# A change to a kernel

A Trainium2 kernel in raw Bass. Each change is traced through the code before it is run; then its result is given, and at the end why.

## The reference

~~~python
import numpy as np
import jax
import jax.numpy as jnp
def _softmax(x, axis=-1):
    return jax.nn.softmax(x, axis=axis)
def _gelu(x):
    return jax.nn.gelu(x, approximate=True)
def _silu(x):
    return jax.nn.silu(x)
def _sigmoid(x):
    return jax.nn.sigmoid(x)
def _layernorm(x, axis=-1, eps=1e-5):
    m = jnp.mean(x, axis=axis, keepdims=True)
    v = jnp.var(x, axis=axis, keepdims=True)
    return (x - m) / jnp.sqrt(v + eps)
def _scatter_add(tgt, idx, src, axis=0):
    return tgt.at[idx].add(src)
def _segment_sum(src, seg, n):
    return jax.ops.segment_sum(src, seg, n)
kernel_name = 'mk_adj_preln_d1_adj_128_10e8f1'
def setup_inputs(seed: int = 0):
    np.random.seed(seed)
    _w = jnp.asarray
    def _rec_inputs():
        import jax
        import jax.numpy as jnp
        _gk = jax.random.key(seed)
        x = -0.000929 + 1 * jax.random.normal(jax.random.fold_in(_gk, 1), (8192, 128), jnp.float32)
        _a = jax.random.bernoulli(jax.random.fold_in(_gk, 2), 0.000488281, (8192, 8192))
        adj = _a.astype(jnp.int32)
        return x, adj
    x, adj = _rec_inputs()
    def _L0_gnn_setup():
        import jax, jax.numpy as jnp
        import numpy as np
        NEG_INF = -9000000000000000.0
        ALPHA = 0.2
        key = jax.random.key(seed)
        k1, k2, k3, k4 = jax.random.split(key, 4)
        N, F_in, F_out = (8192, 128, 128)
        x = jax.random.normal(k1, (N, F_in), dtype=jnp.float32)
        adj = jax.random.randint(k2, (N, N), 0, 2, dtype=jnp.int32)
        W = jax.random.normal(k3, (F_in, F_out), dtype=jnp.float32) * (1.0 / np.sqrt(F_in))
        a = jax.random.normal(k4, (2 * F_out, 1), dtype=jnp.float32) * (1.0 / np.sqrt(2 * F_out))
        return {'x': x, 'adj': adj, 'W': W, 'a': a}
    _L0_gnn_all = _L0_gnn_setup()
    _L0_gnn_in = {k: v for k, v in _L0_gnn_all.items() if k in ('W', 'a', )}
    del _L0_gnn_all
    return {
        "x": x,
        "adj": adj,
        "L0_gnn_W": _L0_gnn_in["W"],
        "L0_gnn_a": _L0_gnn_in["a"],
    }
def reference(x, adj, L0_gnn_W, L0_gnn_a):
    import jax
    import jax.numpy as jnp
    def _L0_gnn_ref(x, adj, W, a):
        import jax, jax.numpy as jnp
        import numpy as np
        NEG_INF = -9000000000000000.0
        ALPHA = 0.2
        h = x @ W
        F_out = h.shape[1]
        a_src = a[:F_out, 0]
        a_dst = a[F_out:, 0]
        s_src = h @ a_src
        s_dst = h @ a_dst
        e = jax.nn.leaky_relu(s_src[:, None] + s_dst[None, :], negative_slope=ALPHA)
        e = jnp.where(adj > 0, e, jnp.float32(NEG_INF))
        attention = jax.nn.softmax(e, axis=1)
        h_prime = attention @ h
        return h_prime
    h = jnp.maximum(_layernorm(x, axis=-1), 0.0)
    x = x + _L0_gnn_ref(h, adj, L0_gnn_W, L0_gnn_a)
    return x
_drawn_inputs = setup_inputs
def setup_inputs(seed=0):
    import zlib
    import numpy as np
    out = dict(_drawn_inputs(seed))
    spreads = {}
    factors = {}
    for name, (base, spread) in spreads.items():
        noise = np.random.default_rng([zlib.crc32(name.encode()), seed]).standard_normal(out[name].shape)
        drawn = base * np.exp(spread * noise) if base else spread * noise
        out[name] = jnp.asarray(drawn.astype(out[name].dtype))
    for name, factor in factors.items():
        out[name] = (out[name] * factor).astype(out[name].dtype)
    return out
~~~

## The kernel

This version passes the check below. Parts that the changes do not touch are left out, as marked.

~~~python
import concourse.bass as bass
from concourse import mybir
from contextlib import ExitStack
P = 128
N = 8192
F = 128
TILES = N // P
QUARTER = TILES // 4
STAT_GROUPS = [(0, 8), (8, 16), (16, 32), (32, 48), (48, 64)]
FOUR = 4
FOURS = TILES // FOUR
BATCH = 2
BATCHES = TILES // BATCH
EARLY_MASKS = (3, 4)
VECTOR_MASKS = {3: (2, 3), 4: (4, 5)}
FIRST_DONE = len(EARLY_MASKS) + sum(len(units) for units in VECTOR_MASKS.values())
BUFS = 4
LOGITS_LAG = 2
SUM_LAG = 3
COUNT_LAG = 1
RECORD_LAG = 2
SUMS_LAG = 4
GROUP_ENDS = (9, 19, 31)
GROUPS = len(GROUP_ENDS)
GROUP_STARTS = (0, 10, 20)
LAST = BATCHES - 1
BY_TILE = (30, 31)
SCALED = (29, 30)
SCALED_BANK = 1
WORD_BANKS = ((6, 7), (0, 4))
BIT_COLS = 512
BITS = N // BIT_COLS
PARTS = 4
UNITS = BATCH * PARTS
PART = N // PARTS
PART_BITS = BITS // PARTS
STORE_RUNS = ((0, 5), (5, 10), (10, 14), (14, 15))
SLOTS = 8
OWN = 6
SHARED = SLOTS - OWN
COLUMNS = 2 * OWN + SHARED
WIDE = 16
ROW = F + 2
S_COL, D_COL = F, F + 1
MORE = WIDE - SLOTS
REC = MORE + 4
REC_S, REC_NODE, REC_ONE = MORE, MORE + 1, MORE + 2
SUMS = F + 2
EPS = 1e-5
ALPHA = 0.2
MASKED = 9e15
EXP_BIAS = 127 * BIT_COLS
MEAN_KEY = EXP_BIAS - 1
MAGIC = 0x5F3759DF
NEWTON_STEPS = 3
SKIP = 100000.0
class Count:
    def __init__(self, sem, credit=0):
        self.sem, self.base, self.n, self.total = sem, credit, 0, credit
    def add(self, ins):
        ins.then_inc(self.sem, 1)
        self.n += 1
        return self.value()
    def value(self):
        return self.base + self.n
    def enter(self, i, per):
        self.total += self.n
        self.base, self.n, self.per = i * per + self.total, 0, per
    def leave(self, times):
        assert self.n == self.per, f"{self.n} signals in the loop's body, not {self.per}"
        self.total += times * self.per
        self.base, self.n = self.total, 0
def gat_kernel(nc, x, adj, W, a, out):
    f32, bf16 = mybir.dt.float32, mybir.dt.bfloat16
    i32, u32 = mybir.dt.int32, mybir.dt.uint32
    ALU, ACT, AX = mybir.AluOpType, mybir.ActivationFunctionType, mybir.AxisListType
    table = nc.dram_tensor("table", (1 + N, ROW), f32).ap()
    mean_place, node_rows = table[0:1, :], table[1:1 + N, :]
    ctx = ExitStack()
    with ctx:
        def sb(name, shape, dt):
            return ctx.enter_context(nc.sbuf_tensor(name, shape, dt))
        def sem(name):
            return ctx.enter_context(nc.semaphore(name))
        adj_buf = sb("adj_buf", [P, UNITS, PART], i32)
        mask_buf = sb("mask_buf", [P, UNITS, PART], bf16)
        gathered = sb("gathered", [P, BUFS, BATCH * SLOTS * ROW], f32)
        g_cols = [gathered[:, buf, :].rearrange("p (k n) -> p k n", n=ROW) for buf in range(BUFS)]
# ... lines 89 to 92 left out
        normed, relu_t = [work[:, 0], work[:, 1]], [work[:, 2], work[:, 3]]
        scaled = work[:, :, :, :].rearrange("p a b f -> p (a b) f")
        e_blk, p_t = normed[0], relu_t[0]
        h_blk = x_all[:, 0:FOUR, :]
# ... lines 97 to 105 left out
        ident = sb("ident", [P, P], f32)
        ones = sb("ones", [P, P], f32)
        ones_b = sb("ones_b", [P, P], bf16)
        before = sb("before", [P, P], bf16)
# ... lines 110 to 137 left out
        both = sb("both", [P, SHARED], f32)
# ... lines 139 to 156 left out
        weight = sb("weight", [P, BATCH, SLOTS], f32)
        weight_s = sb("weight_s", [P, len(SCALED), BATCH, SLOTS], f32)
        r4 = sb("r4", [P, BATCH], f32)
        w_rec = sb("w_rec", [P, REC], f32)
# ... lines 161 to 177 left out
        banks = ctx.enter_context(nc.psum_tensor("banks", [P, 8, 512], f32))
        sums_banks = (5, 1, 5)
        dve_step = sem("dve_step")
        x_loaded = [sem(f"x_loaded{k}") for k in range(len(STAT_GROUPS))]
        w_loaded, iotas, const_made = sem("w_loaded"), sem("iotas"), sem("const_made")
        w_transposed, w_copied, wa_made, w_ready = sem("w_transposed"), sem("w_copied"), sem("wa_made"), sem("w_ready")
        rstd_ready, normed_act, normed_pool, transposed = (
            sem("rstd_ready"), sem("normed_act"), sem("normed_pool"), sem("transposed"))
        relu_ready, projected, rows_ready, sd_ready = sem("relu_ready"), sem("projected"), sem("rows_ready"), sem("sd_ready")
        rows_stored = [sem(f"rows_stored{k}") for k in range(4)]
        r_summed, mean_ready, mean_taken, mean_stored = (
            sem("r_summed"), sem("mean_ready"), sem("mean_taken"), sem("mean_stored"))
        adj_loaded = [sem(f"adj_loaded{k}") for k in range(UNITS // 2)]
        mask_ready, part_packed, words_read = sem("mask_ready"), sem("part_packed"), sem("words_read")
        index_ready = sem("index_ready")
        gathers_done = [sem(f"gathers_done{k}") for k in range(BUFS)]
        end_gathers_done = [sem(f"end_gathers_done{b}") for b in range(BATCH)]
        out_stored = [sem(f"out_stored{g}") for g in range(GROUPS)]
        logits_ready, exp_ready, out_ready = sem("logits_ready"), sem("exp_ready"), sem("out_ready")
        wide_flagged, prefix_ready, one_hot_ready, records_added = (
            sem("wide_flagged"), sem("prefix_ready"), sem("one_hot_ready"), sem("records_added"))
        sums_added, sums_closed = sem("sums_added"), sem("sums_closed")
        records_closed, records_read = sem("records_closed"), sem("records_read")
        w_index_ready, w_gathers, w_logits, w_exp, w_out_ready, w_stored = (
            sem("w_index_ready"), sem("w_gathers"), sem("w_logits"), sem("w_exp"), sem("w_out_ready"), sem("w_stored"))
        weights_ready, row_scaled, row_added = sem("weights_ready"), sem("row_scaled"), sem("row_added")
        unfit_ready, unfit_summed, verdict = sem("unfit_ready"), sem("unfit_summed"), sem("verdict")
        dn_diag, dn_bcast, dn_adj, dn_x, dn_h, dn_out = (
            sem("dn_diag"), sem("dn_bcast"), sem("dn_adj"), sem("dn_x"), sem("dn_h"), sem("dn_out"))
        dn_row, dn_step, dn_sum = sem("dn_row"), sem("dn_step"), sem("dn_sum")
        keys_made, a_loaded = sem("keys_made"), sem("a_loaded")
        dn_max, dn_exp, dn_blk, dn_tr, dn_pt, dn_mm, dn_o = (
            sem("dn_max"), sem("dn_exp"), sem("dn_blk"), sem("dn_tr"), sem("dn_pt"), sem("dn_mm"), sem("dn_o"))
        def rows_of(dram, t, tiles):
            q, c = t // FOUR, t % FOUR
            return dram[q * FOUR * P:(q + 1) * FOUR * P, :].rearrange("(p c) n -> p c n", c=FOUR)[:, c:c + tiles, :]
        def tile_of(buffer, t):
            return buffer[:, bass.ds(t, 1), :].rearrange("p a f -> p (a f)")
        def group_of(i):
            return sum(1 for end in GROUP_ENDS if i > end)
        stores_in = [16 * (sum(1 for lo, _ in STORE_RUNS if group_of(lo * FOUR // BATCH) == g)
                           + (1 + BATCH if end == LAST else 0)) for g, end in enumerate(GROUP_ENDS)]
        def indexed(i, parts=BATCH):
            return i + sum(1 for j in BY_TILE if j < i) + (parts - 1 if i in BY_TILE else 0) + 1
        block = ctx.enter_context(nc.Block())
        @block.sync
        def _(sp):
            for k, (lo, hi) in enumerate(STAT_GROUPS):
                sp.dma_start(x_all[:, lo:hi, :].rearrange("p (q c) f -> p q (c f)", c=FOUR), x[lo * P:hi * P, :].rearrange("(q p c) f -> p q (c f)", p=P, c=FOUR)
                             ).then_inc(x_loaded[k], 16)
            def load_two(i, u):
                source = rows_of(adj, i * BATCH + u // PARTS, 1)[:, 0, u % PARTS * PART:(u % PARTS + 2) * PART]
                sp.dma_start(adj_buf[:, u:u + 2, :].rearrange("p u n -> p (u n)"), source).then_inc(adj_loaded[u // 2], 16)
            def load_batch(i):
                for u in range(0, UNITS, 2):
                    sp.wait_ge(mask_ready, (i - 1) * UNITS + u + 2)
                    load_two(i, u)
            def store_fours(lo, hi, group):
                sp.wait_ge(out_ready, hi * FOUR // BATCH)
                sp.dma_start(out[lo * FOUR * P:hi * FOUR * P, :].rearrange("(q p c) f -> p q (c f)", p=P, c=FOUR),
                             x_all[:, lo * FOUR:hi * FOUR, :].rearrange("p (q c) f -> p q (c f)", c=FOUR)
                             ).then_inc(out_stored[group], 16)
            def store_tiles(t, tiles, ready, group):
                sp.wait_ge(out_ready, ready)
                sp.dma_start(rows_of(out, t, tiles), x_all[:, t:t + tiles, :]).then_inc(out_stored[group], 16)
            for u in range(0, UNITS, 2):
                load_two(0, u)
            for i in range(1, BATCHES):
                load_batch(i)
            for lo, hi in STORE_RUNS:
                store_fours(lo, hi, group_of(lo * FOUR // BATCH))
            store_tiles((LAST - 1) * BATCH, BATCH, LAST, group_of(LAST))
            for b in range(BATCH):
                store_tiles(LAST * BATCH + b, 1, BATCHES + b, group_of(LAST))
            for g in range(GROUPS):
                sp.wait_ge(out_stored[g], stores_in[g])
            sp.wait_ge(w_stored, 16 * GROUPS)
            sp.wait_ge(verdict, 1)
            unfit_nodes = sp.value_load(unfit_n[0:1, 0:1], min_val=0, max_val=N)
            with sp.If(unfit_nodes > 0):
                sp.nop().then_inc(dn_out, 16)
                with sp.Fori(0, TILES) as t:
                    sp.wait_ge(dn_o, t + 1)
                    sp.dma_start(dense_adj, adj[bass.ts(t, P), :]).then_inc(dn_adj, 16)
                    sp.dma_start(x_row, x[bass.ts(t, P), :]).then_inc(dn_x, 16)
                    sp.dma_start(sd_row, node_rows[bass.ts(t, P), S_COL:ROW]).then_inc(dn_x, 16)
                    with sp.Fori(0, TILES // 4) as j:
                        sp.wait_ge(dn_mm, t * (TILES // 4) + j + 1)
                        sp.dma_start(h_blk, node_rows[bass.ts(j, 4 * P), 0:F].rearrange("(b p) f -> p b f", p=P)).then_inc(dn_h, 16)
                    sp.wait_ge(dn_o, t + 2)
                    sp.dma_start(out[bass.ts(t, P), :], o_row).then_inc(dn_out, 16)
                sp.wait_ge(dn_out, 16 * (TILES + 1))
        @block.gpsimd
        def _(pool):
# ... lines 272 to 277 left out
            def normalize(g, par):
                pool.wait_ge(rstd_ready, g + 1)
                if not among_first_two(g):
                    pool.wait_ge(transposed, g - 1)
                for b in (2, 3):
                    t = g * FOUR + b
                    ins = nc.gpsimd.tensor_scalar(normed[par][:, b], x_all[:, t, :], mv_all[:, t, 0:1], rstd[:, t:t + 1],
                                                  ALU.subtract, ALU.mult)
                ins.then_inc(normed_pool, 1)
# ... lines 287 to 296 left out
            def gather(buf, lo, hi, done_sem):
                for k in range(lo, hi):
                    nc.gpsimd.indirect_dma_start(
                        g_cols[buf][:, k, :], None, table, bass.IndirectOffsetOnAxis(index[:, buf, k:k + 1], 0),
                        bounds_check=N, oob_is_err=False).then_inc(done_sem, 16)
            def gather_batch(i):
                buf = i % BUFS
                if i >= BUFS:
                    pool.wait_ge(out_ready, i - BUFS + 1)
                if i == LAST:
                    pool.wait_ge(index_ready, indexed(i, 1))
# ... lines 308 to 311 left out
                elif i in BY_TILE:
# ... lines 313 to 315 left out
                    gather(buf, OWN, COLUMNS, gathers_done[buf])
                else:
                    pool.wait_ge(index_ready, indexed(i))
                    gather(buf, 0, COLUMNS, gathers_done[buf])
            def wide_gather(g):
                pool.wait_ge(w_index_ready, g + 1)
                for k in range(MORE):
                    nc.gpsimd.indirect_dma_start(
                        w_gathered[:, k, :], None, table, bass.IndirectOffsetOnAxis(w_index[:, g, k:k + 1], 0),
                        bounds_check=N, oob_is_err=False).then_inc(w_gathers, 16)
                nc.gpsimd.indirect_dma_start(
                    w_x[:, g, :], None, x, bass.IndirectOffsetOnAxis(w_index[:, g, MORE:MORE + 1], 0),
                    bounds_check=N - 1, oob_is_err=False).then_inc(w_gathers, 16)
            def wide_store(g):
                pool.wait_ge(out_stored[g], stores_in[g])
                pool.wait_ge(w_out_ready, g + 1)
                nc.gpsimd.indirect_dma_start(
                    out, bass.IndirectOffsetOnAxis(w_index[:, g, MORE:MORE + 1], 0), w_x[:, g, :], None,
                    bounds_check=N - 1, oob_is_err=False).then_inc(w_stored, 16)
            for i in range(BATCHES):
                gather_batch(i)
                for g in range(GROUPS - 1):
# ... lines 338 to 343 left out
        def _(act):
# ... lines 345 to 351 left out
            def normalize(g, par):
                act.wait_ge(rstd_ready, g + 1)
                if not among_first_two(g):
                    act.wait_ge(transposed, g - 1)
                for b in (0, 1):
                    t = g * FOUR + b
                    ins = nc.scalar.activation(normed[par][:, b], tile_of(x_all, t), ACT.Identity,
                                               bias=nbias[:, bass.ds(t, 1)], scale=rstd[:, bass.ds(t, 1)])
                ins.then_inc(normed_act, 1)
            def relu_rows(g, par):
                act.wait_ge(transposed, g + 1)
                if not among_first_two(g):
                    act.wait_ge(projected, g - 1)
                nc.scalar.activation(relu_t[par].rearrange("p b f -> p (b f)"), banks[:, par, :], ACT.Relu,
                                     accum_out=r_sums[:, bass.ds(g, 1)]).then_inc(relu_ready, 1)
            def take_rows(g, par):
                act.wait_ge(projected, g + 1)
                nc.scalar.copy(rows_all[:, bass.ds(g * FOUR, FOUR), :].rearrange("p (u w) n -> p u (w n)", u=2),
                               banks[:, 2 + 2 * par:4 + 2 * par, 0:2 * ROW]).then_inc(rows_ready, 1)
            def project(g, par, first=False, last=False):
                if not last:
                    normalize(g + 1, 1 - par)
                relu_rows(g, par)
                if not first:
                    take_rows(g - 1, 1 - par)
            def store_rows(k):
                act.wait_ge(rows_ready, (k + 1) * (FOURS // 4))
                act.dma_start(node_rows[k * QUARTER * P:(k + 1) * QUARTER * P, :].rearrange("(q p c) n -> p q (c n)", p=P, c=FOUR),
                              rows_all[:, k * QUARTER:(k + 1) * QUARTER, :].rearrange("p (q c) n -> p q (c n)", c=FOUR)
                              ).then_inc(rows_stored[k], 16)
            def mask(i, u):
                act.wait_ge(adj_loaded[u // 2], 16 * (i + 1))
                if i > 0:
                    act.wait_ge(part_packed, (i - 1) * UNITS + u + 1)
                nc.scalar.activation(mask_buf[:, u], adj_buf[:, u], ACT.Sign, bias=minus_half[:]).then_inc(mask_ready, 1)
            normalize(0, 0)
            for g in range(FOURS):
                project(g, g % 2, first=(g == 0), last=(g == FOURS - 1))
                if g in EARLY_MASKS:
                    mask(0, EARLY_MASKS.index(g))
                if g in (5, 9, 13):
                    store_rows(g // 4 - 1)
            take_rows(FOURS - 1, 1)
            store_rows(3)
            def softmax(i):
                act.wait_ge(logits_ready, i + 1)
                nc.scalar.activation(prob[:, i % 2], e2[:, i % 2], ACT.Exp).then_inc(exp_ready, 1)
            def softmax_tile(i, b):
                act.wait_ge(logits_ready, i + 1 + b)
                nc.scalar.activation(prob[:, i % 2, b], e2[:, i % 2, b], ACT.Exp).then_inc(exp_ready, 1)
            def wide_softmax(g):
                act.wait_ge(w_logits, g + 1)
                nc.scalar.activation(w_prob[:], w_score[:], ACT.Exp, bias=w_m[:, 0:1]).then_inc(w_exp, 1)
            act.wait_ge(mask_ready, FIRST_DONE)
            for i in range(BATCHES):
                for u in range(FIRST_DONE if i == 0 else 0, UNITS):
                    mask(i, u)
                    if u == 2 and i >= SUM_LAG:
                        softmax(i - SUM_LAG)
                    for g in range(GROUPS - 1):
                        if u == 5 and i == GROUP_ENDS[g] + 7:
                            wide_softmax(g)
                    if u == 6 and i == LAST:
                        softmax(LAST - 2)
            def scale(j):
                act.wait_ge(weights_ready, j + 1)
                for b in range(BATCH):
                    for k in range(SLOTS):
                        n = b * SLOTS + k
                        if j > 0:
                            act.wait_ge(row_added, (j - 1) * BATCH * SLOTS + n + 1)
                        nc.scalar.activation(scaled[:, n], g_view[SCALED[j] % BUFS][b][:, k, 0:F], ACT.Identity,
                                             bias=zeros[:, 0:1], scale=weight_s[:, j, b, k:k + 1]).then_inc(row_scaled, 1)
            scale(0)
            softmax(LAST - 1)
            scale(1)
            for b in range(BATCH):
                softmax_tile(LAST, b)
            wide_softmax(GROUPS - 1)
            act.wait_ge(verdict, 1)
            unfit_nodes = act.value_load(unfit_n[0:1, 0:1], min_val=0, max_val=N)
            with act.If(unfit_nodes > 0):
                act.nop().then_inc(dn_pt, 1)
                with act.Fori(0, TILES) as t:
                    act.wait_ge(dn_max, t + 1)
                    nc.scalar.activation(dense_e, dense_e, ACT.Exp, bias=cols[:, 0:1], accum_out=cols[:, 1:2]
                                         ).then_inc(dn_exp, 1)
                    act.wait_ge(dn_exp, t + 1)
                    with act.Fori(0, TILES // 4) as j:
                        act.wait_ge(dn_tr, t * (TILES // 4) + j + 1)
                        nc.scalar.copy(e_blk, dense_e[:, bass.ds(j * (4 * P), 4 * P)].rearrange("p (b f) -> p b f", b=4)
# ... lines 443 to 447 left out
        def _(dve):
            done = Count(dve_step)
            def settled():
                dve.wait_ge(dve_step, done.value())
# ... lines 452 to 461 left out
            dve.wait_ge(iotas, 6)
            v.tensor_scalar(ident[:], diff, 0.0, None, ALU.is_equal)
            v.tensor_scalar(before[:], diff, 0.0, None, ALU.is_gt)
            done.add(v.tensor_copy(column_1[:], column))
# ... lines 466 to 496 left out
            def masks(units):
                for u in units:
                    dve.wait_ge(adj_loaded[u // 2], 16)
                    done.add(v.tensor_scalar(mask_buf[:, u], adj_buf[:, u], 0.0, 2.0, ALU.is_gt, ALU.mult))
                dve.wait_ge(mask_ready, units[0])
                for u in units:
                    settled()
                    v.tensor_scalar(mask_buf[:, u], mask_buf[:, u], 1.0, None, ALU.subtract).then_inc(mask_ready, 1)
# ... lines 505 to 530 left out
            def find_words(i, b):
                bank = banks[:, WORD_BANKS[i % 2][b]]
                dve.wait_ge(part_packed, i * UNITS + PARTS * (b + 1))
                done.add(v.max(words[:, b, 0:8], bank))
                settled()
                v.match_replace(rest[:, b], words[:, b, 0:8], bank, -float(1 << BITS)).then_inc(words_read, 1)
                dve.wait_ge(words_read, i * BATCH + b + 1)
                done.add(v.max(words[:, b, 8:16], rest[:, b]))
                settled()
            def decode(i, lo=0, hi=BATCH, beside=()):
                B, par = slice(lo, hi), i % BUFS
                beside = iter(beside)
# ... lines 543 to 618 left out
                settled()
                for _ in beside:
                    done.add(v.memset(fence[:], 0.0))
                    settled()
            def make_records(i):
                ring = i % BUFS
                if i >= BUFS:
                    dve.wait_ge(records_added, i - BUFS + 1)
                last_two = slice(WIDE - SHARED, WIDE)
                v.tensor_tensor(ninth[:, 1:2], top[:, 1, SLOTS:SLOTS + 1], moved[:, 0:1], ALU.max)
                v.tensor_copy(ninth[:, 0:1], top[:, 0, SLOTS:SLOTS + 1])
                v.tensor_copy(rec[:, ring, 0, 0:MORE], top[:, 0, SLOTS:])
                v.tensor_copy(rec[:, ring, 1, 0:MORE - SHARED], top[:, 1, SLOTS:WIDE - SHARED])
                v.tensor_tensor(rec[:, ring, 1, MORE - SHARED:MORE], top[:, 1, last_two], moved[:], ALU.max)
                v.scalar_tensor_tensor(unfit[:, 4], top[:, 1, last_two], float(EXP_BIAS), both[:], ALU.is_ge, ALU.mult)
                v.tensor_copy(rec[:, ring, :, REC_S], sd_all[:, i * BATCH:(i + 1) * BATCH, 0])
                done.add(v.tensor_scalar(rec[:, ring, :, REC_NODE], node0[:], float(i // 2 * FOUR * P + i % 2 * BATCH), None, ALU.add))
                settled()
                v.tensor_scalar(is_wide[:, ring], ninth[:], float(EXP_BIAS), None, ALU.is_ge).then_inc(wide_flagged, 1)
                done.add(v.tensor_tensor(unfit_all[:], unfit_all[:], unfit[:], ALU.max))
            def place_wide(i):
                par = i % BUFS
                dve.wait_ge(wide_flagged, i + 1)
                dve.wait_ge(prefix_ready, i + 1)
                v.scalar_tensor_tensor(pos[:], banks[:, 2, 0:BATCH], wide_base[:, 0:1], is_wide[:, par], ALU.add, ALU.mult)
                yield
                v.tensor_tensor(wide_base[:], wide_base[:], banks[:, 2, BATCH:BATCH + 1], ALU.add)
                v.tensor_scalar(unfit[:, 3], pos[:], float(P), None, ALU.subtract)
                if i >= BUFS:
                    dve.wait_ge(sums_added, i - BUFS + 1)
                for b in range(BATCH):
                    ins = v.tensor_scalar(one_hot[:, par, b], column_1[:], pos[:, b:b + 1], None, ALU.is_equal)
                ins.then_inc(one_hot_ready, 1)
                yield
                if i in GROUP_ENDS:
                    v.memset(wide_base[:], 1.0)
                    yield
            def logits(i, lo=0, hi=BATCH):
                par, B, two = i % BUFS, slice(lo, hi), i % 2
                if i == LAST:
                    dve.wait_ge(end_gathers_done[0], 16 * SLOTS)
                    if hi == BATCH:
                        dve.wait_ge(end_gathers_done[1], 16 * OWN)
                else:
                    dve.wait_ge(gathers_done[par], 16 * COLUMNS * (i // BUFS + 1))
                for b in range(lo, hi):
                    v.tensor_scalar(e[:, b], g_view[par][b][:, :, D_COL], sd_all[:, i * BATCH + b, 0:1], None, ALU.add)
                yield
                v.scalar_tensor_tensor(e2[:, two, B], e[:, B], ALPHA, e[:, B], ALU.mult, ALU.max)
                yield
                v.tensor_tensor(e[:, B], e2[:, two, B], masked[:, par, B], ALU.add)
                yield
                v.tensor_reduce(max_sum[:, par, B, 0], e[:, B], AX.X, ALU.max)
                yield
                v.tensor_tensor(e2[:, two, B], e[:, B], max_sum[:, par, B, 0:1].to_broadcast([P, hi - lo, SLOTS]), ALU.subtract
                                ).then_inc(logits_ready, 1)
                yield
            def scaled_weights(j):
                i, two = SCALED[j], SCALED[j] % 2
                sums = max_sum[:, i % BUFS, :, 1]
                dve.wait_ge(exp_ready, i + 1)
                v.tensor_reduce(sums, prob[:, two], AX.X, ALU.add)
                yield
                v.reciprocal(r4[:], sums)
                yield
                v.tensor_tensor(weight_s[:, j], prob[:, two], r4[:].unsqueeze(2).to_broadcast([P, BATCH, SLOTS]), ALU.mult
                                ).then_inc(weights_ready, 1)
                yield
            def take_added(j):
                at = j * BATCH * F
                rows = x_all[:, SCALED[j] * BATCH:(SCALED[j] + 1) * BATCH, :].rearrange("p b f -> p (b f)")
                dve.wait_ge(row_added, (j + 1) * BATCH * SLOTS)
                v.tensor_tensor(rows, rows, banks[:, SCALED_BANK, at:at + BATCH * F], ALU.add).then_inc(out_ready, 1)
            def chained(one, other):
                yield from one
                yield from other
            def alone(steps):
                for _ in steps:
                    done.add(v.memset(fence[:], 0.0))
                    settled()
            def weighted_sum(i, lo=0, hi=BATCH, beside=()):
                par, B, two = i % BUFS, slice(lo, hi), i % 2
                beside = iter(beside)
                dve.wait_ge(exp_ready, i + 1 + (lo if i == LAST else 0))
                l4 = max_sum[:, par, B, 1]
                next(beside, None)
                done.add(v.tensor_reduce(l4, prob[:, two, B], AX.X, ALU.add))
                settled()
                next(beside, None)
                done.add(v.reciprocal(r4[:, B], l4))
                settled()
                next(beside, None)
                done.add(v.tensor_tensor(weight[:, B], prob[:, two, B], r4[:, B].unsqueeze(2).to_broadcast([P, hi - lo, SLOTS]), ALU.mult))
                at = [x_all[:, i * BATCH + b, :] for b in range(BATCH)]
                for k in range(SLOTS):
                    settled()
                    next(beside, None)
                    for b in range(lo, hi):
                        ins = v.scalar_tensor_tensor(at[b], g_view[par][b][:, k, 0:F], weight[:, b, k:k + 1], at[b],
                                                     ALU.mult, ALU.add)
                    if k < SLOTS - 1:
                        done.add(ins)
                ins.then_inc(out_ready, 1)
            def wide_index(g):
                dve.wait_ge(records_closed, g + 1)
# ... lines 724 to 779 left out
            def wide_steps(i):
                for g in range(GROUPS - 1):
                    if i == GROUP_ENDS[g] + 2:
                        wide_index(g)
                    if i == GROUP_ENDS[g] + 6:
                        wide_logits(g)
                    if i == GROUP_ENDS[g] + 7:
                        wide_sum(g)
            for i in range(LAST):
                find_words(i, 0)
                if i in BY_TILE:
                    decode(i, 0, 1)
                if i >= SUM_LAG:
                    weighted_sum(i - SUM_LAG, beside=logits(i - LOGITS_LAG))
                elif i >= LOGITS_LAG:
                    alone(logits(i - LOGITS_LAG))
                find_words(i, 1)
                decode(i, 1 if i in BY_TILE else 0, BATCH, beside=place_wide(i - COUNT_LAG) if i >= COUNT_LAG else ())
                make_records(i)
                wide_steps(i)
            find_words(LAST, 0)
            decode(LAST, 0, 1)
            weighted_sum(LAST - 3, beside=chained(logits(LAST - 2), scaled_weights(0)))
            find_words(LAST, 1)
            decode(LAST, 1, BATCH, beside=place_wide(LAST - 1))
            make_records(LAST)
            alone(logits(LAST - 1))
            alone(place_wide(LAST))
            alone(scaled_weights(1))
            done.add(v.tensor_tensor(unfit_all[:], unfit_all[:], unfit[:], ALU.max))
            settled()
            done.add(v.tensor_reduce(unfit_top[:], unfit_all[:], AX.XY, ALU.max))
            settled()
            v.tensor_scalar(unfit_top[:], unfit_top[:], 0.0, None, ALU.is_gt).then_inc(unfit_ready, 1)
            wide_index(GROUPS - 1)
            dve.wait_ge(unfit_summed, 1)
            v.tensor_copy(unfit_n[:], banks[:, 2, 8:9]).then_inc(verdict, 1)
            take_added(0)
            alone(logits(LAST, 0, 1))
            take_added(1)
            weighted_sum(LAST, 0, 1)
            alone(logits(LAST, 1, BATCH))
            weighted_sum(LAST, 1, BATCH)
            wide_logits(GROUPS - 1)
            wide_sum(GROUPS - 1)
            dve.wait_ge(verdict, 1)
            unfit_nodes = dve.value_load(unfit_n[0:1, 0:1], min_val=0, max_val=N)
            with dve.If(unfit_nodes > 0):
                dve.nop().then_inc(dn_row, 1)
                dve.nop().then_inc(dn_o, 1)
                dve.nop().then_inc(dn_step, 1)
                with dve.Fori(0, FOURS) as q:
                    for c in range(FOUR):
                        dve.wait_ge(dn_bcast, q * FOUR + (c + 1))
                        v.tensor_scalar(d_diag, ident[:], sd_all[:, q * FOUR + c, 1:2], None, ALU.mult).then_inc(dn_diag, 1)
                        dve.wait_ge(dn_bcast, q * FOUR + (c + 2))
                        v.tensor_copy(dense_d[:, bass.ds(q * (FOUR * P), FOUR * P)].rearrange("p (n c) -> p n c", c=FOUR)[:, :, c],
# ... lines 837 to 842 left out
                    def dense_settled():
                        dve.wait_ge(dn_step, dense.value())
# ... lines 845 to 867 left out
        def _(pe):
            mm = nc.tensor.matmul
            pe.wait_ge(const_made, 1)
            pe.wait_ge(w_loaded, 16)
            nc.tensor.transpose(banks[:, 6, 0:P], w_ext[:, 0:F], ident[:]).then_inc(w_transposed, 1)
            pe.wait_ge(w_copied, 1)
            pe.wait_ge(a_loaded, 32)
            mm(banks[:, 7, 0:2], w_t, a_sb[:], start=True, stop=True).then_inc(wa_made, 1)
            pe.wait_ge(w_ready, 1)
            def transpose_rows(g, par):
                pe.wait_ge(normed_act, g + 1)
                pe.wait_ge(normed_pool, g + 1)
                if not among_first_two(g):
                    pe.wait_ge(relu_ready, g - 1)
                for b in range(FOUR):
                    ins = nc.tensor.transpose(banks[:, par, b * P:(b + 1) * P], normed[par][:, b], ident[:])
                ins.then_inc(transposed, 1)
            def project(g, par):
                pe.wait_ge(relu_ready, g + 1)
                if not among_first_two(g):
                    pe.wait_ge(rows_ready, g - 1)
                for b in range(FOUR):
                    at = b % 2 * ROW
                    ins = mm(banks[:, 2 + 2 * par + b // 2, at:at + ROW], relu_t[par][:, b], w_ext[:], start=True, stop=True)
                ins.then_inc(projected, 1)
            def project_pair(q, last=False):
                transpose_rows(2 * q + 1, 1)
                project(2 * q, 0)
                if not last:
                    transpose_rows(2 * q + 2, 0)
                project(2 * q + 1, 1)
# ... lines 899 to 901 left out
            pe.wait_ge(r_summed, 1)
            mm(banks[:, 0, 0:F], r_sum_cols[:], w_ext[:, 0:F], start=True, stop=True).then_inc(mean_ready, 1)
            pe.wait_ge(rows_ready, FOURS)
            pe.wait_ge(keys_made, 1)
            def pack(i, u):
                b, h = u // PARTS, u % PARTS
                bank = banks[:, WORD_BANKS[i % 2][b]]
                pe.wait_ge(mask_ready, i * UNITS + u + 1)
                if h == 0:
                    if i >= 2:
                        pe.wait_ge(words_read, (i - 2) * BATCH + b + 1)
                    if i == 1:
                        pe.wait_ge(mean_taken, 1)
                    mm(bank, ones_b[0:3, :], key_rows[0:3, :], start=True, stop=False)
                for c in range(PART_BITS):
                    ins = mm(bank, bit_ident[:, h * PART_BITS + c], mask_buf[:, u, c * BIT_COLS:(c + 1) * BIT_COLS],
                             start=False, stop=(h == PARTS - 1 and c == PART_BITS - 1))
                ins.then_inc(part_packed, 1)
            def count_wide(i):
                wide = is_wide[:, i % BUFS]
                pe.wait_ge(wide_flagged, i + 1)
                if i > 0:
                    pe.wait_ge(one_hot_ready, i)
                for b in range(BATCH):
                    mm(banks[:, 2, b:b + 1], before[:], wide[:, b:b + 1], start=True, stop=(b == 0))
                    for c in range(b):
                        mm(banks[:, 2, b:b + 1], ones_b[:], wide[:, c:c + 1], start=False, stop=(c == b - 1))
                for b in range(BATCH):
                    ins = mm(banks[:, 2, BATCH:BATCH + 1], ones_b[:], wide[:, b:b + 1], start=(b == 0), stop=(b == BATCH - 1))
                ins.then_inc(prefix_ready, 1)
            def add_records(i):
                if i in GROUP_STARTS:
                    if i > 0:
                        pe.wait_ge(records_read, group_of(i))
                    add_zeros(records, start=True, stop=False)
                pe.wait_ge(one_hot_ready, i + 1)
                for b in range(BATCH):
                    ins = mm(banks[:, 3, 0:REC], one_hot[:, i % BUFS, b], rec[:, i % BUFS, b], start=False, stop=False)
                ins.then_inc(records_added, 1)
                if i in GROUP_ENDS:
                    add_zeros(records, start=False, stop=True).then_inc(records_closed, 1)
            def add_sums(i):
                group = group_of(i)
                if i in GROUP_STARTS:
                    if sums_banks[group] in sums_banks[:group]:
                        pe.wait_ge(w_out_ready, sums_banks.index(sums_banks[group]) + 1)
                    add_zeros(sums[group], start=True, stop=False)
                pe.wait_ge(out_ready, i + 1 + (BATCH - 1 if i == LAST else 0))
                bank = sums_banks[group]
                for b in range(BATCH):
                    mm(banks[:, bank, 0:F], one_hot[:, i % BUFS, b], x_all[:, i * BATCH + b, :], start=False, stop=False)
                    ins = mm(banks[:, bank, F:SUMS], one_hot[:, i % BUFS, b], max_sum[:, i % BUFS, b], start=False, stop=False)
                ins.then_inc(sums_added, 1)
                if i in GROUP_ENDS:
                    add_zeros(sums[group], start=False, stop=True).then_inc(sums_closed, 1)
            def add_zeros(region, start, stop):
                return mm(region, ones[:], zeros[:, 0:region.shape[1]], start=start, stop=stop)
            records = banks[:, 3, 0:REC]
            sums = [banks[:, bank, 0:SUMS] for bank in sums_banks]
            for i in range(BATCHES):
                pack(i, 0)
                if i >= SUMS_LAG:
                    add_sums(i - SUMS_LAG)
                for u in (1, 2):
                    pack(i, u)
                if i >= RECORD_LAG:
                    add_records(i - RECORD_LAG)
                pack(i, 3)
                if i >= COUNT_LAG:
                    count_wide(i - COUNT_LAG)
                for u in range(4, UNITS):
                    pack(i, u)
            def add_rows(j, lo, hi):
                for n in range(lo, hi):
                    k = n % SLOTS
                    at = (j * BATCH + n // SLOTS) * F
                    pe.wait_ge(row_scaled, j * BATCH * SLOTS + n + 1)
                    mm(banks[:, SCALED_BANK, at:at + F], ident[:], scaled[:, n], start=(k == 0), stop=(k == SLOTS - 1)
                       ).then_inc(row_added, 1)
            add_sums(LAST - 3)
            add_rows(0, 0, SLOTS)
            add_records(LAST - 1)
            add_rows(0, SLOTS, BATCH * SLOTS)
            count_wide(LAST)
            add_records(LAST)
            pe.wait_ge(unfit_ready, 1)
            mm(banks[:, 2, 8:9], ones[:], unfit_top[:], start=True, stop=True).then_inc(unfit_summed, 1)
            add_sums(LAST - 2)
            add_rows(1, 0, BATCH * SLOTS)
            for i in (LAST - 1, LAST):
                add_sums(i)
            pe.wait_ge(verdict, 1)
            unfit_nodes = pe.value_load(unfit_n[0:1, 0:1], min_val=0, max_val=N)
            with pe.If(unfit_nodes > 0):
                pe.nop().then_inc(dn_bcast, 1)
                pe.nop().then_inc(dn_tr, 1)
                pe.nop().then_inc(dn_mm, 1)
                with pe.Fori(0, TILES) as j:
                    pe.wait_ge(dn_diag, j + 1)
                    pe.wait_ge(dn_row, j + 1)
                    mm(banks[:, 4, 0:P], ones[:], d_diag, start=True, stop=True).then_inc(dn_bcast, 1)
                pe.wait_ge(dn_row, TILES + 2)
                with pe.Fori(0, TILES) as t:
                    pe.wait_ge(dn_o, t + 1)
                    mm(banks[:, 5, 0:F], ones[:], d_diag, start=True, stop=False)
                    with pe.Fori(0, TILES // 4) as j:
                        at = t * (TILES // 4) + j
                        pe.wait_ge(dn_blk, at + 1)
                        pe.wait_ge(dn_pt, at + 1)
                        for b in range(4):
                            ins = nc.tensor.transpose(banks[:, 4, b * P:(b + 1) * P], e_blk[:, b], ident[:])
                        ins.then_inc(dn_tr, 1)
                        pe.wait_ge(dn_pt, at + 2)
                        pe.wait_ge(dn_h, 16 * at + 16)
                        for b in range(4):
                            ins = mm(banks[:, 5, 0:F], p_t[:, b], h_blk[:, b], start=False, stop=False)
                        ins.then_inc(dn_mm, 1)
                    mm(banks[:, 5, 0:F], ones[:], d_diag, start=False, stop=True).then_inc(dn_sum, 1)
def among_first_two(g):
    return isinstance(g, int) and g < 2
def kernel(**inputs):
    import numpy as np
    import concourse.bacc as bacc
    from concourse.bass_utils import run_bass_kernel_spmd
    nc = bacc.Bacc("TRN2", target_bir_lowering=False, num_devices=1)
    arrays, args = {}, []
    for name in ("x", "adj", "L0_gnn_W", "L0_gnn_a"):
        arrays[f"in_{name}"] = np.ascontiguousarray(inputs[name])
        args.append(nc.dram_tensor(f"in_{name}", arrays[f"in_{name}"].shape,
                                   mybir.dt.from_np(arrays[f"in_{name}"].dtype), kind="ExternalInput").ap())
    args.append(nc.dram_tensor("out", (N, F), mybir.dt.float32, kind="ExternalOutput").ap())
    gat_kernel(nc, *args)
    return run_bass_kernel_spmd(nc, [arrays], core_ids=[0]).results[0]["out"]
~~~

## The check

Each version is built for the chip and then run in the instruction-level simulator with its race detector on. The run must end, and the outputs must be finite and agree with the reference within bounds. A version can fail by a data race, a semaphore race, a deadlock, NaN or inf, wrong values, a read of memory that it has not written, or a refusal by the build. The simulator fills memory that was never written with NaN and refuses most reads of bytes that still belong to an earlier tile. The race detector takes semaphore waits and drains, with what follows from them, as order. Queue order serves between TensorE's matmuls and transposes, except in the row-tile case below; on another engine it does not order a compute instruction's write after an earlier compute instruction's read, whatever the distance. It also counts as data races, when nothing orders them, two engines on one PSUM bank and 32-partition quadrant, reads included; two matmuls from different row tiles of one tiling mode into one bank and quadrant; and two Pool instructions in which different Q7 cores both read or both write the same 16 partitions, the cores being counted from each operand's start partition. A wait on an engine's compute instruction covers its earlier compute instructions. Most reads of SBUF or PSUM bytes last written under another tensor's name are refused, padding included.

## Change 1, to the kernel above

~~~diff
--- before.py
+++ after.py
@@ -20,13 +20,17 @@
 COUNT_LAG = 1
 RECORD_LAG = 2
 SUMS_LAG = 4
+SPREAD = (11, 21)
+SPREAD_UNIT = 4
+EIGHT = 8
+PIECES = P // EIGHT
 GROUP_ENDS = (9, 19, 31)
 GROUPS = len(GROUP_ENDS)
 GROUP_STARTS = (0, 10, 20)
 LAST = BATCHES - 1
 BY_TILE = (30, 31)
-SCALED = (29, 30)
-SCALED_BANK = 1
+SCALED = (28, 29, 30)
+SCALED_AT = ((6, 0), (1, 0), (7, 0))
 WORD_BANKS = ((6, 7), (0, 4))
 BIT_COLS = 512
 BITS = N // BIT_COLS
@@ -201,6 +205,7 @@
         w_index_ready, w_gathers, w_logits, w_exp, w_out_ready, w_stored = (
             sem("w_index_ready"), sem("w_gathers"), sem("w_logits"), sem("w_exp"), sem("w_out_ready"), sem("w_stored"))
         weights_ready, row_scaled, row_added = sem("weights_ready"), sem("row_scaled"), sem("row_added")
+        last_loaded = sem("last_loaded")
         unfit_ready, unfit_summed, verdict = sem("unfit_ready"), sem("unfit_summed"), sem("verdict")
         dn_diag, dn_bcast, dn_adj, dn_x, dn_h, dn_out = (
             sem("dn_diag"), sem("dn_bcast"), sem("dn_adj"), sem("dn_x"), sem("dn_h"), sem("dn_out"))
@@ -219,6 +224,9 @@
                            + (1 + BATCH if end == LAST else 0)) for g, end in enumerate(GROUP_ENDS)]
         def indexed(i, parts=BATCH):
             return i + sum(1 for j in BY_TILE if j < i) + (parts - 1 if i in BY_TILE else 0) + 1
+        def landed(i, u):
+            pieces = sum(PIECES - 1 for j in SPREAD if j <= i) if u // 2 == SPREAD_UNIT // 2 else 0
+            return 16 * (i + 1 + pieces)
         block = ctx.enter_context(nc.Block())
         @block.sync
         def _(sp):
@@ -227,11 +235,22 @@
                              ).then_inc(x_loaded[k], 16)
             def load_two(i, u):
                 source = rows_of(adj, i * BATCH + u // PARTS, 1)[:, 0, u % PARTS * PART:(u % PARTS + 2) * PART]
-                sp.dma_start(adj_buf[:, u:u + 2, :].rearrange("p u n -> p (u n)"), source).then_inc(adj_loaded[u // 2], 16)
+                place = adj_buf[:, u:u + 2, :].rearrange("p u n -> p (u n)")
+                if i in SPREAD and u == SPREAD_UNIT:
+                    for n in range(PIECES):
+                        lo = n // 4 * 32 + n % 4
+                        sp.dma_start(place[lo:lo + 29:4], source[lo:lo + 29:4]).then_inc(adj_loaded[u // 2], 16)
+                else:
+                    sp.dma_start(place, source).then_inc(adj_loaded[u // 2], 16)
             def load_batch(i):
                 for u in range(0, UNITS, 2):
                     sp.wait_ge(mask_ready, (i - 1) * UNITS + u + 2)
-                    load_two(i, u)
+                    if i == LAST and u == UNITS - 2:
+                        source = rows_of(adj, i * BATCH + u // PARTS, 1)[:, 0, :]
+                        sp.dma_start(adj_buf[:, u, :], source[:, N - 2 * PART:N - PART]).then_inc(adj_loaded[u // 2], 16)
+                        sp.dma_start(adj_buf[:, u + 1, :], source[:, N - PART:N]).then_inc(last_loaded, 16)
+                    else:
+                        load_two(i, u)
             def store_fours(lo, hi, group):
                 sp.wait_ge(out_ready, hi * FOUR // BATCH)
                 sp.dma_start(out[lo * FOUR * P:hi * FOUR * P, :].rearrange("(q p c) f -> p q (c f)", p=P, c=FOUR),
@@ -380,7 +399,10 @@
                               rows_all[:, k * QUARTER:(k + 1) * QUARTER, :].rearrange("p (q c) n -> p q (c n)", c=FOUR)
                               ).then_inc(rows_stored[k], 16)
             def mask(i, u):
-                act.wait_ge(adj_loaded[u // 2], 16 * (i + 1))
+                if i == LAST and u == UNITS - 1:
+                    act.wait_ge(last_loaded, 16)
+                else:
+                    act.wait_ge(adj_loaded[u // 2], landed(i, u))
                 if i > 0:
                     act.wait_ge(part_packed, (i - 1) * UNITS + u + 1)
                 nc.scalar.activation(mask_buf[:, u], adj_buf[:, u], ACT.Sign, bias=minus_half[:]).then_inc(mask_ready, 1)
@@ -423,8 +445,9 @@
                         nc.scalar.activation(scaled[:, n], g_view[SCALED[j] % BUFS][b][:, k, 0:F], ACT.Identity,
                                              bias=zeros[:, 0:1], scale=weight_s[:, j, b, k:k + 1]).then_inc(row_scaled, 1)
             scale(0)
+            scale(1)
             softmax(LAST - 1)
-            scale(1)
+            scale(2)
             for b in range(BATCH):
                 softmax_tile(LAST, b)
             wide_softmax(GROUPS - 1)
@@ -685,13 +708,10 @@
                                 ).then_inc(weights_ready, 1)
                 yield
             def take_added(j):
-                at = j * BATCH * F
+                bank, left = SCALED_AT[j]
                 rows = x_all[:, SCALED[j] * BATCH:(SCALED[j] + 1) * BATCH, :].rearrange("p b f -> p (b f)")
                 dve.wait_ge(row_added, (j + 1) * BATCH * SLOTS)
-                v.tensor_tensor(rows, rows, banks[:, SCALED_BANK, at:at + BATCH * F], ALU.add).then_inc(out_ready, 1)
-            def chained(one, other):
-                yield from one
-                yield from other
+                v.tensor_tensor(rows, rows, banks[:, bank, left:left + BATCH * F], ALU.add).then_inc(out_ready, 1)
             def alone(steps):
                 for _ in steps:
                     done.add(v.memset(fence[:], 0.0))
@@ -799,13 +819,16 @@
                 wide_steps(i)
             find_words(LAST, 0)
             decode(LAST, 0, 1)
-            weighted_sum(LAST - 3, beside=chained(logits(LAST - 2), scaled_weights(0)))
+            alone(scaled_weights(0))
+            alone(logits(LAST - 2))
+            alone(scaled_weights(1))
+            alone(place_wide(LAST - 1))
             find_words(LAST, 1)
-            decode(LAST, 1, BATCH, beside=place_wide(LAST - 1))
+            decode(LAST, 1, BATCH)
             make_records(LAST)
             alone(logits(LAST - 1))
             alone(place_wide(LAST))
-            alone(scaled_weights(1))
+            alone(scaled_weights(2))
             done.add(v.tensor_tensor(unfit_all[:], unfit_all[:], unfit[:], ALU.max))
             settled()
             done.add(v.tensor_reduce(unfit_top[:], unfit_all[:], AX.XY, ALU.max))
@@ -815,8 +838,9 @@
             dve.wait_ge(unfit_summed, 1)
             v.tensor_copy(unfit_n[:], banks[:, 2, 8:9]).then_inc(verdict, 1)
             take_added(0)
+            take_added(1)
             alone(logits(LAST, 0, 1))
-            take_added(1)
+            take_added(2)
             weighted_sum(LAST, 0, 1)
             alone(logits(LAST, 1, BATCH))
             weighted_sum(LAST, 1, BATCH)
@@ -972,13 +996,13 @@
                 for u in range(4, UNITS):
                     pack(i, u)
             def add_rows(j, lo, hi):
+                bank, left = SCALED_AT[j]
                 for n in range(lo, hi):
-                    k = n % SLOTS
-                    at = (j * BATCH + n // SLOTS) * F
+                    k, at = n % SLOTS, left + n // SLOTS * F
                     pe.wait_ge(row_scaled, j * BATCH * SLOTS + n + 1)
-                    mm(banks[:, SCALED_BANK, at:at + F], ident[:], scaled[:, n], start=(k == 0), stop=(k == SLOTS - 1)
+                    mm(banks[:, bank, at:at + F], ident[:], scaled[:, n], start=(k == 0), stop=(k == SLOTS - 1)
                        ).then_inc(row_added, 1)
-            add_sums(LAST - 3)
+            pe.wait_ge(words_read, LAST * BATCH)
             add_rows(0, 0, SLOTS)
             add_records(LAST - 1)
             add_rows(0, SLOTS, BATCH * SLOTS)
@@ -986,9 +1010,10 @@
             add_records(LAST)
             pe.wait_ge(unfit_ready, 1)
             mm(banks[:, 2, 8:9], ones[:], unfit_top[:], start=True, stop=True).then_inc(unfit_summed, 1)
-            add_sums(LAST - 2)
             add_rows(1, 0, BATCH * SLOTS)
-            for i in (LAST - 1, LAST):
+            add_sums(LAST - 3)
+            add_rows(2, 0, BATCH * SLOTS)
+            for i in range(LAST - 2, BATCHES):
                 add_sums(i)
             pe.wait_ge(verdict, 1)
             unfit_nodes = pe.value_load(unfit_n[0:1, 0:1], min_val=0, max_val=N)
~~~

### Trace

1. The diff, hunk by hunk.
- Constants: `SPREAD`, `SPREAD_UNIT`, `EIGHT`, `PIECES`=16. `SCALED` grows from (29, 30) to (28, 29, 30). `SCALED_AT` gives banks 6, 1 and 7, each at column 0. `weight_s` becomes [P,3,2,8].
- New semaphore `last_loaded`; new helper `landed`.
- `load_two` cuts unit pair 4-5 of batches 11 and 21 into 16 DMAs of 8 partitions. `load_batch` cuts the last pair of batch 31 in two.
- `mask` waits on `landed(i, u)` or `last_loaded`.
- Scalar tail: scale(0), scale(1), softmax(30), scale(2).
- `take_added` reads the bank from `SCALED_AT`; `chained` goes.
- Vector tail: weighted_sum(28) goes; scaled_weights 0, 1, 2, `place_wide(LAST - 1)` and three `take_added` calls move.
- TensorE tail: `add_rows` uses new banks, a `words_read` wait replaces the early `add_sums(LAST - 3)`, and the sums move later.

2. Do the 16 pieces cover all partitions once? `lo = n // 4 * 32 + n % 4`, slice `lo:lo+29:4`. n=0 gives 0,4,..,28; n=3 gives 3,7,..,31; n=4 gives 32,..,60; n=15 has lo=99 and gives 99,..,127 with stop 128. Each covers 8 partitions, and four of them fill a block of 32. `source` is cut by the same slice, so rows match. The partition step sits in dim 0, where the Trainium skill's DMA page takes the partition from; the only later dim runs along the row. That is a legal transfer.

3. Are the counts right? For `adj_loaded[2]`, batches 0..10 give 11 DMAs and batch 11 gives 16, in all 27. `landed(11,4)` = 16*(12+15) = 16*27. At i=12 it is 16*28. At i=21 it is 16*(22+30) = 16*52: 20 plain batches of 0..20, 16 for batch 11, 16 for batch 21, total 52. At i=31: 16*62 = 30 plain + 32. Other pairs give 16*(i+1). Every wait is for the full total then issued. The next batch's load waits `mask_ready` at (i-1)*8+6, after both masks that waited for the previous total. The vector `masks` wait of 16 concerns batch 0, with one DMA per pair.

4. Last pair of batch 31: u=6 goes to `adj_loaded[3]`, count 32, and `landed(31,6)`=16*32. u=7 goes to `last_loaded`, and only `mask(31,7)` waits for it. Source columns N-2*PART..N-PART and N-PART..N are parts 2 and 3 of tile b=1, as before. Both writes follow `mask_ready` 30*8+8, so the old contents are consumed. Closed.

5. Vector tail, first part. After i=30, `out_ready`=28 and `logits_ready`=29 (batches 0..28). scaled_weights(0) waits `exp_ready` 29, which is softmax(28), issued at i=31 after mask(31,2). find_words(31,0) already needed mask(31,3), so it has been reached. Is `prob[:, 0]` overwritten before it is read? softmax(30) is the next writer and waits `logits_ready` 31, signalled after scaled_weights(0) settled. Closed.
logits(29) writes `e2[:, 1]`, last read by softmax(27); weighted_sum(27) waited `exp_ready` 28. `gathers_done[1]` needs gather_batch(29), which needs `out_ready` 26: met.
scaled_weights(1) waits `exp_ready` 30, softmax(29), placed after mask(31,6). That mask needs `part_packed` 247 from batch 30 and the load of batch 31. TensorE's loop trip 31 may first block on add_sums(27), `out_ready` 28: met; add_records(29), `one_hot_ready` 30: met; count_wide(30), `wide_flagged` 31: met by make_records(30). No cycle.

6. place_wide(30) now runs alone: `prefix_ready` 31 comes from count_wide(30) above and `sums_added` 27 from add_sums(26) in trip 30. Its three instruction groups are separated by the fence memset and `settled()`. `pos`, `wide_base` and `unfit[:, 3]` were last read before several settles. decode(31,1) with an empty `beside` has the form decode(0) uses; its partly omitted body is not guessed at. `max_sum` rings 0 and 1 were last read by add_sums(24) and (25), awaited by place_wide(28) and (29); ring 2 by add_sums(26), awaited by place_wide(30) before logits(30); ring 3 by add_sums(27), awaited as `sums_added` 28 in place_wide(31).

7. Are banks 6 and 7 free for `add_rows`? Even batches pack into (6, 7), so batch 30 is the last user; batch 31 uses (0, 4). The vector reader is find_words(30, b), whose match_replace raises `words_read` to 61 and 62. `pe.wait_ge(words_read, LAST * BATCH)` is 62, so both banks are read out. The earlier `v.max` on each bank is covered by the same engine's later increment. Bank 1 was the group-1 sums bank, read in wide_sum(1) at i=26; add_rows(1) waits `row_scaled`, which follows `weights_ready` from the vector queue, after that read. Its body is partly omitted, but its place in the queue is printed.
Two accumulations of 8 per bank, at columns 0 and 128, run one after the other; the second start clears bits only after the first has closed, and data stays, as the PSUM page states.

8. Do vector reads meet TensorE writes in one bank? take_added(0) waits `row_added` 16 and reads bank 6; take_added(1) waits 32 and reads bank 1; take_added(2) waits 48 and reads bank 7. No matmul returns to a bank after its count. add_rows(2) into bank 7 may overlap take_added(1) in bank 1, a different bank. add_sums(28) writes bank 5. No collision.

9. Scalar tail: scale(1) element n waits `row_added` n+1, and scale(2) waits 17+n, so `scaled[:, n]` is overwritten only after its matmul. add_rows(0) is issued before anything needing scale(1). scale(0) overwrites projection buffers whose readers lie before all packing.
Gathered buffers 0, 1, 2 are not reused, since gather_batch(31) fills buffer 3 after `out_ready` 28, which is batch 27 and is met.

10. The cross-engine cycle, in full. TensorE: add_rows(0, first half) needs scale(0); add_records(30) needs `one_hot_ready` 31; then the second half; count_wide(31) needs make_records(31). Vector: logits(30), place_wide(31) needing `prefix_ready` 32, then scaled_weights(2) needing softmax(30), behind scale(1), which needs only `row_added` 16 and `weights_ready` 2. Then `unfit_ready`; TensorE passes add_records(31), sums unfit, runs add_rows(1). Vector: take_added(0), `out_ready` 29; take_added(1), 30. TensorE: add_sums(28) needs 29: met. add_rows(2) needs scale(2): `weights_ready` 3 and `row_added` 32, met. take_added(2) gives 31. add_sums(29), (30), (31) need 30, 31, 33. All are met.

11. Stores: the (14,15) run waits `out_ready` 30, batches 28 and 29, both added by then. Batch 30 waits 31, the tiles of 31 wait 32 and 33. The increments keep batch order. `max_sum[..., 1]` of batch 28 is written in scaled_weights(0), before out_ready 29 lets add_sums(28) read it. `weight_s` grows by 64 bytes per partition, so no space sum is needed.

12. Forecast: no fault found. The riskiest new access is the matmul into banks 6 and 7 after batch 30's words; `pe.wait_ge(words_read, LAST * BATCH)` closes it. Leftover risk lies in the omitted bodies and in the builder's handling of the stepped partition slice.

Verdict before the run: it passes the check (chance of passing: 88 in 100).

### Result

The version passed the check.

## Why change 1 passed

A near version failed with a data race:

~~~text
PsumBankConflict: PSUM bank conflict (core 0): DVE READ(banks) and the earlier PE WRITE(banks) both use PSUM bank 1, partitions 0-31, and nothing orders them: the earlier instruction is PE instruction #1609 and engine DVE is only synchronized with PE instructions through #1599.
Prior Instruction I-9921 :  PE Matmult wait:S[row_scaled]>=38 out=[dt.float32@banks_set+768:[[4096, 128], [1, 128]]] in=[dt.float32@work_set+640:[[2048, 128], [1, 128]], dt.float32@ident_set:[[128, 128], [1, 128]]] start_tensor_calc=False stop_tensor_calc=False tile_size=(128, 128) tile_position=(0, 0)  update:S[row_added]++1
[cut]
~~~

From that version to this one:

~~~diff
--- before.py
+++ after.py
@@ -31,5 +31,5 @@
 BY_TILE = (30, 31)
 SCALED = (28, 29, 30)
-SCALED_AT = ((6, 0), (1, 0), (1, 2 * 128))
+SCALED_AT = ((6, 0), (1, 0), (7, 0))
 WORD_BANKS = ((6, 7), (0, 4))
 BIT_COLS = 512
~~~

The easiest place to break is the vector read of `take_added(1)` beside the matmuls of `add_rows(2)`. TensorE reaches `add_rows(2)` after `add_sums(LAST - 3)`, whose `out_ready` wait is for 29. That is the increment of `take_added(0)`, so it says nothing about `take_added(1)`. `scale(2)` waits for `weights_ready` 3 and `row_added` counts, which do not cover that read either. The two may overlap, and only `SCALED_AT = ((6, 0), (1, 0), (7, 0))` keeps them in different banks.

The near version put the third entry at `(1, 2 * 128)`. Its message names `row_scaled>=38`, which is j=2, n=5, and `banks_set+768`, which is bank 1, column 256. `take_added(1)` waits for `row_added` 32. If #1599 is that 32nd matmul, four matmuls of `add_sums(28)` and six of `add_rows(2)` give #1609, so the unnamed DVE read is very likely `take_added(1)`. Disjoint columns do not help: the message and the Trainium skill's PSUM page both count bank and quadrant.

In the first kernel `add_rows(1, ...)` shared bank 1 with `take_added(0)`, but stood behind `add_sums(LAST - 2)`, whose wait for `out_ready` 30 covered that read. Bank 7 is free by `pe.wait_ge(words_read, LAST * BATCH)`, 62.

The trace in hindsight. The forecast was right. Step 8 decided it: it named the possible overlap of `add_rows(2)` with `take_added(1)` and closed it by the different banks, exactly where the near version fails. Step 7 adds that bank 7 has been read out by `words_read` 62.

Step 6 is false in "Its three instruction groups": `place_wide(30)` has two, because 30 is not in `GROUP_ENDS` and the `wide_base` memset is skipped. The conclusion stands.

Steps 6 and 7 rest partly on left-out bodies, `decode` and `wide_sum`. The pass settles for the simulator the doubts left in step 12, those bodies and the stepped partition slice; it shows nothing about the chip.

To carry over. When accumulations are added or moved at a kernel's tail, check for each vector read of a PSUM bank which wait orders it before the next matmul into that same bank and quadrant; a wait met by an earlier read's increment does not cover it, and disjoint columns do not separate the two.
